# Semaphore thresholds, chain bases and transpose-bank numbering in the pipelined feed-forward block

A Trainium2 kernel in raw Bass, reviewed for correctness before it was run.

## The reference

~~~python
import numpy as np
import jax
import jax.numpy as jnp
def _softmax(x, axis=-1):
    return jax.nn.softmax(x, axis=axis)
def _gelu(x):
    return jax.nn.gelu(x, approximate=True)
def _silu(x):
    return jax.nn.silu(x)
def _sigmoid(x):
    return jax.nn.sigmoid(x)
def _layernorm(x, axis=-1, eps=1e-05):
    m = jnp.mean(x, axis=axis, keepdims=True)
    v = jnp.var(x, axis=axis, keepdims=True)
    return (x - m) / jnp.sqrt(v + eps)
def _scatter_add(tgt, idx, src, axis=0):
    return tgt.at[idx].add(src)
def _segment_sum(src, seg, n):
    return jax.ops.segment_sum(src, seg, n)
kernel_name = 'mk_seq_preln_d1_jaxref_r4_ad0c8f'
def setup_inputs(seed: int=0):
    np.random.seed(seed)
    _w = jnp.asarray
    def _L0_attn_setup():
        import jax, jax.numpy as jnp
        import numpy as np
        DT_RANK = 64
        D_STATE = 16
        def _selective_scan(u, delta, A, Bm, Cm):
            deltaA = jnp.exp(delta[..., None] * A[None, None])
            deltaB_u = delta[..., None] * Bm[:, :, None, :] * u[..., None]
            def step(h, inp):
                dA, dBu, c = inp
                h = dA * h + dBu
                y = jnp.einsum('bdn,bn->bd', h, c)
                return (h, y)
            b, l, d = u.shape
            h0 = jnp.zeros((b, d, A.shape[1]), dtype=u.dtype)
            xs = (jnp.moveaxis(deltaA, 1, 0), jnp.moveaxis(deltaB_u, 1, 0), jnp.moveaxis(Cm, 1, 0))
            _, ys = jax.lax.scan(step, h0, xs)
            return jnp.moveaxis(ys, 0, 1)
        key = jax.random.key(seed)
        ks = jax.random.split(key, 6)
        B, L, Di = (2, 512, 512)
        x = jax.random.normal(ks[0], (B, L, Di), dtype=jnp.float32)
        W_xproj = jax.random.normal(ks[1], (DT_RANK + 2 * D_STATE, Di), dtype=jnp.float32) * Di ** (-0.5)
        W_dt = jax.random.uniform(ks[2], (Di, DT_RANK), dtype=jnp.float32, minval=-DT_RANK ** (-0.5), maxval=DT_RANK ** (-0.5))
        dt = jnp.exp(jax.random.uniform(ks[3], (Di,), dtype=jnp.float32) * (np.log(0.1) - np.log(0.001)) + np.log(0.001))
        b_dt = dt + jnp.log(-jnp.expm1(-dt))
        A_log = jnp.log(jnp.broadcast_to(jnp.arange(1, D_STATE + 1, dtype=jnp.float32), (Di, D_STATE)))
        D_param = jnp.ones((Di,), dtype=jnp.float32)
        return {'x': x, 'W_xproj': W_xproj, 'W_dt': W_dt, 'b_dt': b_dt, 'A_log': A_log, 'D_param': D_param}
    _L0_attn_in = _L0_attn_setup()
    def _L0_ffn_setup():
        import jax, jax.numpy as jnp
        import numpy as np
        EPS = 1e-06
        Q_B = 128.0
        def layer_norm(x):
            mean = jnp.mean(x, axis=-1, keepdims=True)
            var = jnp.var(x, axis=-1, keepdims=True)
            return (x - mean) / jnp.sqrt(var + EPS)
        def absmax_quant(x):
            gamma = jnp.max(jnp.abs(x), axis=-1, keepdims=True)
            x_hat = jnp.clip(x * Q_B / gamma, -Q_B + EPS, Q_B - EPS)
            return x_hat * gamma / Q_B
        def ternarize_weights(w):
            gamma = jnp.mean(jnp.abs(w))
            return jnp.sign(jnp.round(w / (gamma + EPS))) * gamma
        def bitlinear(x, w):
            xn = layer_norm(x)
            x_hat = xn + jax.lax.stop_gradient(absmax_quant(xn) - xn)
            w_hat = w + jax.lax.stop_gradient(ternarize_weights(w) - w)
            return jnp.einsum('bsd,od->bso', x_hat, w_hat)
        key = jax.random.key(seed)
        k1, k2, k3 = jax.random.split(key, 3)
        B, S, D = (4, 512, 512)
        x = jax.random.normal(k1, (B, S, D), dtype=jnp.float32)
        w_fc = jax.random.normal(k2, (4 * D, D), dtype=jnp.float32) / np.sqrt(D)
        w_proj = jax.random.normal(k3, (D, 4 * D), dtype=jnp.float32) / np.sqrt(4 * D)
        return {'x': x, 'w_fc': w_fc, 'w_proj': w_proj}
    _L0_ffn_in = _L0_ffn_setup()
    _d = {'L0_attn_x': _L0_attn_in['x'], 'L0_attn_W_xproj': _L0_attn_in['W_xproj'], 'L0_attn_W_dt': _L0_attn_in['W_dt'], 'L0_attn_b_dt': _L0_attn_in['b_dt'], 'L0_attn_A_log': _L0_attn_in['A_log'], 'L0_attn_D_param': _L0_attn_in['D_param'], 'L0_ffn_w_fc': _L0_ffn_in['w_fc'], 'L0_ffn_w_proj': _L0_ffn_in['w_proj']}
    _x0 = _d['L0_attn_x']
    _d['L0_attn_x'] = jax.random.normal(jax.random.fold_in(jax.random.key(seed), 1), (4, 1024, 512), dtype=_x0.dtype)
    del _x0
    return _d
def reference(L0_attn_x, L0_attn_W_xproj, L0_attn_W_dt, L0_attn_b_dt, L0_attn_A_log, L0_attn_D_param, L0_ffn_w_fc, L0_ffn_w_proj):
    def _L0_attn_ref(x, W_xproj, W_dt, b_dt, A_log, D_param):
        import jax, jax.numpy as jnp
        import numpy as np
        DT_RANK = 64
        D_STATE = 16
        def _selective_scan(u, delta, A, Bm, Cm):
            deltaA = jnp.exp(delta[..., None] * A[None, None])
            deltaB_u = delta[..., None] * Bm[:, :, None, :] * u[..., None]
            def step(h, inp):
                dA, dBu, c = inp
                h = dA * h + dBu
                y = jnp.einsum('bdn,bn->bd', h, c)
                return (h, y)
            b, l, d = u.shape
            h0 = jnp.zeros((b, d, A.shape[1]), dtype=u.dtype)
            xs = (jnp.moveaxis(deltaA, 1, 0), jnp.moveaxis(deltaB_u, 1, 0), jnp.moveaxis(Cm, 1, 0))
            _, ys = jax.lax.scan(step, h0, xs)
            return jnp.moveaxis(ys, 0, 1)
        x_dbl = jnp.einsum('bld,ed->ble', x, W_xproj)
        dlt = x_dbl[..., :DT_RANK]
        Bm = x_dbl[..., DT_RANK:DT_RANK + D_STATE]
        Cm = x_dbl[..., DT_RANK + D_STATE:]
        delta = jax.nn.softplus(jnp.einsum('blr,dr->bld', dlt, W_dt) + b_dt)
        A = -jnp.exp(A_log.astype(jnp.float32))
        y = _selective_scan(x, delta, A, Bm, Cm)
        return y + x * D_param[None, None, :]
    def _L0_ffn_ref(x, w_fc, w_proj):
        import jax, jax.numpy as jnp
        import numpy as np
        EPS = 1e-06
        Q_B = 128.0
        def layer_norm(x):
            mean = jnp.mean(x, axis=-1, keepdims=True)
            var = jnp.var(x, axis=-1, keepdims=True)
            return (x - mean) / jnp.sqrt(var + EPS)
        def absmax_quant(x):
            gamma = jnp.max(jnp.abs(x), axis=-1, keepdims=True)
            x_hat = jnp.clip(x * Q_B / gamma, -Q_B + EPS, Q_B - EPS)
            return x_hat * gamma / Q_B
        def ternarize_weights(w):
            gamma = jnp.mean(jnp.abs(w))
            return jnp.sign(jnp.round(w / (gamma + EPS))) * gamma
        def bitlinear(x, w):
            xn = layer_norm(x)
            x_hat = xn + jax.lax.stop_gradient(absmax_quant(xn) - xn)
            w_hat = w + jax.lax.stop_gradient(ternarize_weights(w) - w)
            return jnp.einsum('bsd,od->bso', x_hat, w_hat)
        h = bitlinear(x, w_fc)
        h = jax.nn.gelu(h, approximate=False)
        return bitlinear(h, w_proj)
    x = L0_attn_x
    x = x + _L0_attn_ref(_layernorm(x, axis=-1), L0_attn_W_xproj, L0_attn_W_dt, L0_attn_b_dt, L0_attn_A_log, L0_attn_D_param)
    x = x + _L0_ffn_ref(_layernorm(x, axis=-1), L0_ffn_w_fc, L0_ffn_w_proj)
    return x
_drawn_inputs = setup_inputs
def setup_inputs(seed=0):
    import zlib
    import numpy as np
    out = dict(_drawn_inputs(seed))
    spreads = {'L0_attn_D_param': (1.0, 0.2)}
    factors = {}
    for name, (base, spread) in spreads.items():
        noise = np.random.default_rng([zlib.crc32(name.encode()), seed]).standard_normal(out[name].shape)
        drawn = base * np.exp(spread * noise) if base else spread * noise
        out[name] = jnp.asarray(drawn.astype(out[name].dtype))
    for name, factor in factors.items():
        out[name] = (out[name] * factor).astype(out[name].dtype)
    return out
~~~

## The kernel before

This version deadlocked:

~~~text
DeadlockException: Deadlock detected!
simulate(): machine quiescent with 7 timeline(s) still parked — deadlock:
  core 0 I-10000: parked on SemWait { wait: SyncWait { sync_type: semaphore, id: 155, ant_name: Some("o_full"), wait_mode: sem_ge_reg, wait_value: None, wait_reg: Some("DVE_tmp_9912") }, receive_overhead_ns: 11 }
  core 0 I-10474: parked on SemWait { wait: SyncWait { sync_type: semaphore, id: 156, ant_name: Some("res_done"), wait_mode: sem_ge_reg, wait_value: None, wait_reg: Some("SP_tmp_8125") }, receive_overhead_ns: 0 }
  core 0 I-10488: parked on DeviceAcquire { device: Engine { engine: Pool, component: WAIT_STAGE }, role: OTHER, parts: DeviceParts { mask: 65535, mode: 0 } }
  core 0 I-8342: parked on SemWait { wait: SyncWait { sync_type: semaphore, id: 160, ant_name: Some("hmax_ready"), wait_mode: sem_ge_reg, wait_value: None, wait_reg: Some("Pool_tmp_8339") }, receive_overhead_ns: 35 }
  core 0 I-8606: parked on SemWait { wait: SyncWait { sync_type: semaphore, id: 153, ant_name: Some("z_full"), wait_mode: sem_ge_reg, wait_value: None, wait_reg: Some("Activation_tmp_8603") }, receive_overhead_ns: 8 }
  core 0 I-8608: parked on DeviceAcquire { device: Engine { engine: Activation, component: WAIT_STAGE }, role: OTHER, parts: DeviceParts { mask: 65535, mode: 0 } }
  core 0 I-8948: parked on SemWait { wait: SyncWait { sync_type: semaphore, id: 156, ant_name: Some("res_done"), wait_mode: sem_ge_reg, wait_value: None, wait_reg: Some("PE_tmp_8898") }, receive_overhead_ns: 12 }
[cut]
~~~

~~~python
from contextlib import ExitStack
import concourse.bass as bass
from concourse import mybir
ALU = mybir.AluOpType
ACT = mybir.ActivationFunctionType
AX = mybir.AxisListType
F32 = mybir.dt.float32
F16 = mybir.dt.float16
P = 128
LN_EPS = 1e-5
BIT_EPS = 1e-6
QB = 128.0
def build(nc, x, wx_t, wdt_t, b_dt, a_log, d_param, w1_t, w2_t, out):
    B, L, D = x.shape
    NS = a_log.shape[2]
    R = wdt_t.shape[0]
    F = w1_t.shape[1]
    ND = D // P
    CH = 512
    NT = CH // P
    HALVES = L // CH
    STEPS = NS * ND
    FC = F // P
    NB = F // 512
    TILES = B * L // P
    XRING = 4
    xc = x.rearrange("b l d -> (b l) d").rearrange("(c a p) d -> p c a d", p=P, a=NT)
    oc = out.rearrange("b l d -> (b l) d").rearrange("(i p) d -> p i d", p=P)
    x1_dram = nc.dram_tensor("x1_dram", (B * L, D), F32).ap()
    x1c = x1_dram.rearrange("(c a p) d -> p c a d", p=P, a=NT)
    x1i = x1_dram.rearrange("(i p) d -> p i d", p=P)
    c_dram = nc.dram_tensor("c_dram", (B * HALVES, NS, CH), F32).ap()
    with ExitStack() as ctx:
        def sb(name, shape, dt=F32):
            return ctx.enter_context(nc.sbuf_tensor(name, shape, dt))
        def ps(name, shape, dt=F32):
            return ctx.enter_context(nc.psum_tensor(name, shape, dt))
        def sem(name):
            return ctx.enter_context(nc.semaphore(name))
        ident = sb("ident", [P, P])
        ones = sb("ones", [P, P])
        diag_d = sb("diag_d", [P, ND, P])
        wx = sb("wx", [P, ND, R + 2 * NS])
        wdt = sb("wdt", [R, D])
        bdt = sb("bdt", [P, ND])
        dpar = sb("dpar", [P, ND])
        neg_a = sb("neg_a", [P, ND, NS])
        w1 = sb("w1", [P, ND, F], F16)
        w2 = sb("w2", [P, FC, D], F16)
        wsum = sb("wsum", [P, 2])
        gam = sb("gam", [P, 2])
        thr = sb("thr", [P, 2])
        nthr = sb("nthr", [P, 2])
        mhalf = sb("mhalf", [P, 4])
        ln_eps = sb("ln_eps", [P, 4])
        bit_eps = sb("bit_eps", [P, 1])
        spare = sb("spare", [P, 1])
        xin = sb("xin", [P, 2, NT, D])
        s1 = sb("s1", [P, NT * D])
        ut = sb("ut", [P, ND, CH])
        delta = sb("delta", [P, 2, ND, CH])
        dut = sb("dut", [P, 2, NT, D])
        s2 = [dut[:, k].rearrange("p a d -> p (a d)") for k in range(2)]
        dc = sb("dc", [R + NS, CH])
        bt = sb("bt", [P, 2, NT, NS])
        bs = sb("bs", [P, 2, NT, D])
        da = sb("da", [P, 4, CH])
        hh = sb("hh", [P, 4, CH])
        pp = sb("pp", [P, 2, CH])
        hst = sb("hst", [P, STEPS])
        st6 = sb("st6", [P, NT, 6])
        mv = sb("mv", [P, NT, 2])
        rs = sb("rs", [P, NT])
        cb = sb("cb", [P, 2, NS * CH])
        w1_raw = cb[:, 0, :]
        w2_raw = cb[:, 1, :]
        y = ps("y", [P, NT, 512])
        dbu = ps("dbu", [P, 2, 512])
        aux = ps("aux", [P, 2, 512])
        w_in = sem("w_in")
        x_in = [sem(f"x_in{k}") for k in range(2)]
        raw_in = sem("raw_in")
        const_ready = sem("const_ready")
        id_ready = sem("id_ready")
        prep = sem("prep")
        abs_done = sem("abs_done")
        gam_psum = sem("gam_psum")
        gam_ready = sem("gam_ready")
        tern_done = sem("tern_done")
        mv_ready = sem("mv_ready")
        bn_ready = sem("bn_ready")
        ve_ready = sem("ve_ready")
        rs_ready = sem("rs_ready")
        u_ready = sem("u_ready")
        aux_full = sem("aux_full")
        aux_free = sem("aux_free")
        ut_ready = sem("ut_ready")
        dc_ready = sem("dc_ready")
        c_stored = sem("c_stored")
        cb_in = [sem(f"cb_in{k}") for k in range(2)]
        z_ready = sem("z_ready")
        absz_ready = sem("absz_ready")
        e_ready = sem("e_ready")
        l_ready = sem("l_ready")
        dchain = sem("dchain")
        du_ready = sem("du_ready")
        dut_ready = sem("dut_ready")
        skip_done = sem("skip_done")
        bs_ready = sem("bs_ready")
        btr_done = sem("btr_done")
        exp_ready = sem("exp_ready")
        scan_done = sem("scan_done")
        prod_done = sem("prod_done")
        rtr_done = sem("rtr_done")
        y_done = sem("y_done")
        x1_added = sem("x1_added")
        x1_out = sem("x1_out")
        state_saved = sem("state_saved")
        AUXN = 14
        BTR0, SCAN0, PROD0, RTR0, AUX0 = 8, 4, 4, 2, 2
        def chunk(b, h):
            return b * HALVES + h
        def carry_wait(value):
            if not isinstance(value, int):
                nc.vector.tensor_copy(spare[:, :], ones[:, 0:1])
        def batches(eng, batch):
            with eng.Fori(0, B - 1) as b:
                batch(b, True)
            batch(B - 1, False)
        with nc.Block() as block:
            @block.sync
            def _(sp):
                sp.dma_start(xin[:, 0], xc[:, 0]).then_inc(x_in[0], 16)
                sp.dma_start(wx[:, :, :], wx_t.rearrange("(a p) e -> p a e", p=P)).then_inc(w_in, 16)
                sp.dma_start(wdt[:, :], wdt_t).then_inc(w_in, 16)
                sp.dma_start(bdt[:, :], b_dt).then_inc(w_in, 16)
                sp.dma_start(dpar[:, :], d_param).then_inc(w_in, 16)
                sp.dma_start(neg_a[:, :, :], a_log).then_inc(w_in, 16)
                sp.dma_start(w1_raw, w1_t.rearrange("(a p) f -> p a f", p=P)).then_inc(raw_in, 16)
                sp.dma_start(w2_raw, w2_t.rearrange("(a p) f -> p a f", p=P)).then_inc(raw_in, 16)
                sp.dma_start(xin[:, 1], xc[:, 1]).then_inc(x_in[1], 16)
                def spread_c(b, h):
                    c = chunk(b, h)
                    sp.wait_ge(dc_ready, c + 1)
                    sp.dma_start(c_dram[bass.ds(c, 1)].rearrange("o n t -> (o n) t"), dc[R:R + NS, :]).then_inc(c_stored, 16)
                    sp.wait_ge(c_stored, c * 16 + 16)
                    if isinstance(b, int) and b == 0:
                        sp.wait_ge(tern_done, 2)
                    else:
                        sp.wait_ge(prod_done, c * STEPS + (PROD0 - STEPS))
                    sp.dma_start(cb[:, h, :], c_dram[bass.ds(c, 1)].rearrange("o n t -> (o n t)").partition_broadcast(P)).then_inc(cb_in[h], 16)
                spread_c(0, 0)
                def batch(b, more):
                    for h in range(HALVES):
                        c = chunk(b, h)
                        if h + 1 < HALVES:
                            spread_c(b, h + 1)
                        elif more:
                            spread_c(b + 1, 0)
                        sp.wait_ge(x1_added, c + 2)
                        sp.dma_start(x1c[:, bass.ds(c, 1)], xin[:, h:h + 1]).then_inc(x1_out, 16)
                        if more:
                            sp.wait_ge(x1_out, c * 16 + 16)
                            sp.dma_start(xin[:, h:h + 1], xc[:, bass.ds(c + 2, 1)]).then_inc(x_in[h], 16)
                batches(sp, batch)
                sp.wait_ge(x1_out, 16 * B * HALVES)
            @block.gpsimd
            def _(pool):
                nc.gpsimd.memset(ident[:, :], 0.0).then_inc(id_ready, 1)
                nc.gpsimd.memset(ones[:, :], 1.0).then_inc(id_ready, 1)
                nc.gpsimd.memset(mhalf[:, :], -0.5).then_inc(const_ready, 1)
                nc.gpsimd.memset(ln_eps[:, :], LN_EPS).then_inc(const_ready, 1)
                nc.gpsimd.memset(bit_eps[:, :], BIT_EPS).then_inc(const_ready, 1)
                pool.wait_ge(id_ready, 2)
                nc.gpsimd.affine_select(out=ident[:, :], in_=ident[:, :], compare_op=ALU.not_equal, fill=1.0,
                                        base=0, pattern=[[-1, P]], channel_multiplier=1).then_inc(id_ready, 1)
                pool.wait_ge(const_ready, 3)
                def rstd(c):
                    pool.wait_ge(mv_ready, c + 1)
                    nc.gpsimd.tensor_tensor(rs[:, :], mv[:, :, 1], ln_eps[:, :], ALU.add).then_inc(ve_ready, 1)
                    pool.wait_ge(ve_ready, c + 1)
                    nc.gpsimd.tensor_tensor(rs[:, :], rs[:, :], mhalf[:, :], ALU.pow).then_inc(rs_ready, 1)
                def du(c, h):
                    pool.wait_ge(dchain, c * 4 + 4)
                    nc.gpsimd.tensor_tensor(s1[:, :], delta[:, h].rearrange("p a t -> p (a t)"),
                                            ut[:, :, :].rearrange("p a t -> p (a t)"), ALU.mult).then_inc(du_ready, 1)
                rstd(0)
                du(0, 0)
                pool.sem_inc(prod_done, PROD0)
                def batch(b, more):
                    for h in range(HALVES):
                        c = chunk(b, h)
                        nxt = h + 1 < HALVES or more
                        pool.wait_ge(cb_in[h], b * 16 + 16)
                        for s in range(STEPS):
                            if nxt and s == 7:
                                rstd(c + 1)
                            if nxt and s == 50:
                                du(c + 1, 1 - h)
                            n = s // ND
                            pool.wait_ge(scan_done, c * STEPS + (SCAN0 + s + 1))
                            if h + 1 < HALVES:
                                nc.gpsimd.tensor_tensor(hst[:, s:s + 1], hh[:, s % 4, CH - 1:CH], ones[:, 0:1],
                                                        ALU.mult).then_inc(state_saved, 1)
                            pool.wait_ge(rtr_done, c * STEPS + (s + 1))
                            nc.gpsimd.tensor_tensor(pp[:, s % 2], hh[:, s % 4], cb[:, h, n * CH:(n + 1) * CH],
                                                    ALU.mult).then_inc(prod_done, 1)
                batches(pool, batch)
            @block.scalar
            def _(act):
                act.wait_ge(w_in, 5 * 16)
                nc.scalar.activation(neg_a[:, :, :], neg_a[:, :, :], ACT.Exp).then_inc(prep, 1)
                act.wait_ge(raw_in, 32)
                nc.scalar.activation(w1[:, :, :].rearrange("p a f -> p (a f)"), w1_raw, ACT.Abs,
                                     accum_out=wsum[:, 0:1]).then_inc(abs_done, 1)
                act.sem_inc(aux_free, AUX0)
                def evac(k, dst, src, ready, **kw):
                    act.wait_ge(aux_full, k + 1)
                    nc.scalar.activation(dst, src, ACT.Identity, **kw).then_inc(aux_free, 1)
                def chained(c, k):
                    act.wait_ge(aux_free, c * AUXN + (AUX0 + k))
                def evac_ut(c):
                    act.wait_ge(skip_done, c + 1)
                    for a in range(ND):
                        act.wait_ge(aux_full, c * AUXN + (a + 1))
                        nc.scalar.activation(ut[:, a], aux[:, a % 2], ACT.Copy).then_inc(aux_free, 1)
                def evac_proj(c, h):
                    act.wait_ge(aux_full, c * AUXN + 5)
                    if not (isinstance(c, int) and c == 0):
                        act.wait_ge(c_stored, c * 16)
                    nc.scalar.activation(dc[:, :], aux[0:R + NS, 0], ACT.Copy).then_inc(aux_free, 1)
                    act.wait_ge(aux_free, c * AUXN + (AUX0 + 5))
                    act.sem_inc(dc_ready, 1)
                    act.wait_ge(aux_full, c * AUXN + 6)
                    nc.scalar.activation(bt[:, h], aux[:, 1, 0:NT * NS].rearrange("p (a n) -> p a n", a=NT),
                                         ACT.Copy).then_inc(aux_free, 1)
                def evac_z(c, h):
                    for a in range(ND):
                        act.wait_ge(aux_full, c * AUXN + (7 + a))
                        nc.scalar.activation(delta[:, h, a], aux[:, a % 2], ACT.Identity,
                                             bias=bdt[:, a:a + 1]).then_inc(aux_free, 1)
                def softplus_parts(c, h):
                    act.wait_ge(aux_free, c * AUXN + (AUX0 + 10))
                    nc.scalar.activation(s2[h], delta[:, h].rearrange("p a t -> p (a t)"), ACT.Abs).then_inc(absz_ready, 1)
                    act.wait_ge(absz_ready, c + 1)
                    nc.scalar.activation(s1[:, :], s2[h], ACT.Exp, scale=-1.0).then_inc(e_ready, 1)
                    act.wait_ge(e_ready, c + 1)
                    nc.scalar.activation(s2[h], s1[:, :], ACT.Ln, bias=1.0).then_inc(l_ready, 1)
                def evac_dut(c, h):
                    for a in range(NT):
                        act.wait_ge(aux_full, c * AUXN + (11 + a))
                        nc.scalar.activation(dut[:, h, a], aux[:, a % 2], ACT.Copy).then_inc(aux_free, 1)
                evac_ut(0)
                evac_proj(0, 0)
                evac_z(0, 0)
                softplus_parts(0, 0)
                evac_dut(0, 0)
                def batch(b, more):
                    for h in range(HALVES):
                        c = chunk(b, h)
                        nxt = h + 1 < HALVES or more
                        act.wait_ge(aux_free, c * AUXN + (AUX0 + AUXN))
                        for s in range(STEPS):
                            n, a = divmod(s, ND)
                            if nxt and s == 16:
                                evac_ut(c + 1)
                            if nxt and s == 24:
                                evac_proj(c + 1, 1 - h)
                            if nxt and s == 30:
                                evac_z(c + 1, 1 - h)
                            if nxt and s == 38:
                                softplus_parts(c + 1, 1 - h)
                            if nxt and s == 58:
                                evac_dut(c + 1, 1 - h)
                            if a == 0:
                                act.wait_ge(btr_done, c * STEPS + (s + BTR0 - 4))
                                for t in range(NT):
                                    i = nc.scalar.activation(bs[:, n % 2, t], dut[:, h, t], ACT.Copy,
                                                             scale=bt[:, h, t, n:n + 1])
                                i.then_inc(bs_ready, 1)
                            act.wait_ge(scan_done, c * STEPS + (s + 1))
                            nc.scalar.activation(da[:, s % 4], delta[:, h, a], ACT.Exp,
                                                 scale=neg_a[:, a, n:n + 1]).then_inc(exp_ready, 1)
                act.wait_ge(prep, 2)
                batches(act, batch)
            @block.tensor
            def _(pe):
                pe.wait_ge(id_ready, 3)
                pe.wait_ge(w_in, 5 * 16)
                pe.wait_ge(abs_done, 2)
                nc.tensor.matmul(y[:, 0, 0:2], ones[:, :], wsum[:, :], start=True, stop=True).then_inc(gam_psum, 1)
                pe.sem_inc(rtr_done, RTR0)
                pe.sem_inc(btr_done, BTR0)
                pe.sem_inc(skip_done, 1)
                def make_ut(c):
                    pe.wait_ge(u_ready, c + 1)
                    for a in range(ND):
                        pe.wait_ge(aux_free, c * AUXN + (a + 1))
                        for t in range(NT):
                            i = nc.tensor.transpose(aux[:, a % 2, t * P:(t + 1) * P],
                                                    s1[:, t * D + a * P:t * D + (a + 1) * P], ident[:, :])
                        i.then_inc(aux_full, 1)
                def project(c):
                    pe.wait_ge(aux_free, c * AUXN + (AUX0 + 4))
                    for a in range(ND):
                        i = nc.tensor.matmul(aux[0:R + NS, 0], wx[:, a, 0:R + NS], ut[:, a], start=(a == 0), stop=(a == ND - 1))
                    i.then_inc(aux_full, 1)
                    for t in range(NT):
                        for a in range(ND):
                            i = nc.tensor.matmul(aux[:, 1, t * NS:(t + 1) * NS], ut[:, a, t * P:(t + 1) * P],
                                                 wx[:, a, R + NS:R + 2 * NS], start=(a == 0), stop=(a == ND - 1))
                    i.then_inc(aux_full, 1)
                def make_z(c):
                    for a in range(ND):
                        pe.wait_ge(aux_free, c * AUXN + (7 + a))
                        nc.tensor.matmul(aux[:, a % 2], wdt[:, a * P:(a + 1) * P], dc[0:R, :],
                                         start=True, stop=True).then_inc(aux_full, 1)
                def make_dut(c):
                    pe.wait_ge(du_ready, c + 1)
                    for t in range(NT):
                        pe.wait_ge(aux_free, c * AUXN + (11 + t))
                        for a in range(ND):
                            i = nc.tensor.transpose(aux[:, t % 2, a * P:(a + 1) * P],
                                                    s1[:, a * CH + t * P:a * CH + (t + 1) * P], ident[:, :])
                        i.then_inc(aux_full, 1)
                make_ut(0)
                project(0)
                make_z(0)
                make_dut(0)
                pe.wait_ge(prep, 3)
                pe.wait_ge(gam_ready, 1)
                def batch(b, more):
                    for h in range(HALVES):
                        c = chunk(b, h)
                        nxt = h + 1 < HALVES or more
                        def spread_b(s):
                            n, a = divmod(s, ND)
                            pe.wait_ge(bs_ready, c * NS + (n + 1))
                            pe.wait_ge(scan_done, c * STEPS + (SCAN0 + s - 1))
                            for t in range(NT):
                                i = nc.tensor.transpose(dbu[:, s % 2, t * P:(t + 1) * P],
                                                        bs[:, n % 2, t, a * P:(a + 1) * P], ident[:, :])
                            i.then_inc(btr_done, 1)
                        def skip():
                            pe.wait_ge(x1_added, c + 1)
                            for t in range(NT):
                                for a in range(ND):
                                    i = nc.tensor.matmul(y[:, t, a * P:(a + 1) * P], ut[:, a, t * P:(t + 1) * P],
                                                         diag_d[:, a], start=(a == 0), stop=False, skip_group_check=True)
                            i.then_inc(skip_done, 1)
                        def gather(s):
                            n, a = divmod(s, ND)
                            pe.wait_ge(prod_done, c * STEPS + (PROD0 + s + 1))
                            for t in range(NT):
                                i = nc.tensor.matmul(y[:, t, a * P:(a + 1) * P], pp[:, s % 2, t * P:(t + 1) * P],
                                                     ident[:, :], is_transpose=True, start=False,
                                                     stop=(s == STEPS - 1), skip_group_check=True)
                            i.then_inc(rtr_done, 1)
                        for s in range(STEPS):
                            spread_b(s)
                            if s == 2:
                                skip()
                            if s >= 2:
                                gather(s - 2)
                            if nxt and s == 14:
                                make_ut(c + 1)
                            if nxt and s == 22:
                                project(c + 1)
                            if nxt and s == 28:
                                make_z(c + 1)
                            if nxt and s == 56:
                                make_dut(c + 1)
                        gather(STEPS - 2)
                        gather(STEPS - 1)
                        pe.wait_ge(rtr_done, c * STEPS + (RTR0 + STEPS))
                        pe.sem_inc(y_done, 1)
                batches(pe, batch)
            @block.vector
            def _(dve):
                def stats(c, h):
                    dve.wait_ge(x_in[h], c * 8 + (16 - 8 * h))
                    if not (isinstance(c, int) and c == 0):
                        dve.wait_ge(u_ready, c)
                    for t in range(NT):
                        i = nc.vector.bn_stats(st6[:, t], xin[:, h, t])
                    i.then_inc(bn_ready, 1)
                    dve.wait_ge(bn_ready, c + 1)
                    carry_wait(c)
                    for t in range(NT):
                        i = nc.vector.bn_aggr(mv[:, t], st6[:, t])
                    i.then_inc(mv_ready, 1)
                def normalise(c, h):
                    dve.wait_ge(rs_ready, c + 1)
                    if not (isinstance(c, int) and c == 0):
                        dve.wait_ge(aux_full, c * AUXN)
                    for t in range(NT):
                        i = nc.vector.tensor_scalar(s1[:, t * D:(t + 1) * D], xin[:, h, t], mv[:, t, 0:1], rs[:, t:t + 1],
                                                    ALU.subtract, ALU.mult)
                    i.then_inc(u_ready, 1)
                def softplus(c, h):
                    z = delta[:, h].rearrange("p a t -> p (a t)")
                    dve.wait_ge(l_ready, c + 1)
                    nc.vector.scalar_tensor_tensor(z, z, 0.0, s2[h], ALU.max, ALU.add).then_inc(dchain, 1)
                    dve.wait_ge(dchain, c * 4 + 1)
                    nc.vector.tensor_scalar(s2[h], s1[:, :], 1.0, 1.0, ALU.add, ALU.subtract).then_inc(dchain, 1)
                    dve.wait_ge(dchain, c * 4 + 2)
                    nc.vector.tensor_tensor(s2[h], s1[:, :], s2[h], ALU.subtract).then_inc(dchain, 1)
                    dve.wait_ge(dchain, c * 4 + 3)
                    nc.vector.tensor_tensor(z, z, s2[h], ALU.add).then_inc(dchain, 1)
                stats(0, 0)
                normalise(0, 0)
                dve.wait_ge(raw_in, 32)
                nc.vector.tensor_reduce(wsum[:, 1:2], w2_raw, AX.X, ALU.add, apply_absolute_value=True).then_inc(abs_done, 1)
                softplus(0, 0)
                dve.wait_ge(prep, 1)
                nc.vector.tensor_scalar(neg_a[:, :, :], neg_a[:, :, :], -1.0, None, ALU.mult).then_inc(prep, 1)
                for a in range(ND):
                    i = nc.vector.tensor_scalar(diag_d[:, a], ident[:, :], dpar[:, a:a + 1], None, ALU.mult)
                i.then_inc(prep, 1)
                dve.wait_ge(gam_psum, 1)
                nc.vector.tensor_scalar(gam[:, :], y[:, 0, 0:2], 1.0 / (D * F), None, ALU.mult).then_inc(gam_ready, 1)
                dve.wait_ge(gam_ready, 1)
                nc.vector.tensor_scalar(thr[:, :], gam[:, :], BIT_EPS, 0.5, ALU.add, ALU.mult).then_inc(gam_ready, 1)
                dve.wait_ge(gam_ready, 2)
                nc.vector.tensor_scalar(nthr[:, :], thr[:, :], -1.0, None, ALU.mult).then_inc(gam_ready, 1)
                dve.wait_ge(gam_ready, 3)
                for k, (raw, w) in enumerate(((w1_raw, w1), (w2_raw, w2))):
                    wf = w[:, :, :].rearrange("p a f -> p (a f)")
                    nc.vector.tensor_scalar(wf, raw, nthr[:, k:k + 1], None, ALU.is_lt).then_inc(gam_ready, 1)
                    dve.wait_ge(gam_ready, 4 + k)
                    nc.vector.scalar_tensor_tensor(wf, raw, thr[:, k:k + 1], wf, ALU.is_gt, ALU.subtract).then_inc(tern_done, 1)
                dve.sem_inc(scan_done, SCAN0)
                dve.sem_inc(x1_added, 1)
                def batch(b, more):
                    for h in range(HALVES):
                        c = chunk(b, h)
                        nxt = h + 1 < HALVES or more
                        def add_x(cc, hx):
                            dve.wait_ge(y_done, cc + 1)
                            for t in range(NT):
                                i = nc.vector.tensor_tensor(xin[:, hx, t], y[:, t], xin[:, hx, t], ALU.add)
                            i.then_inc(x1_added, 1)
                        for s in range(STEPS):
                            if h > 0 and s == 2:
                                add_x(c - 1, h - 1)
                            if nxt and s == 4:
                                stats(c + 1, 1 - h)
                            if nxt and s == 10:
                                normalise(c + 1, 1 - h)
                            if nxt and s == 44:
                                softplus(c + 1, 1 - h)
                            dve.wait_ge(exp_ready, c * STEPS + (s + 1))
                            dve.wait_ge(btr_done, c * STEPS + (BTR0 + s + 1))
                            dve.wait_ge(prod_done, c * STEPS + (s + 1))
                            if h > 0:
                                dve.wait_ge(state_saved, b * STEPS + (s + 1))
                            nc.vector.tensor_tensor_scan(hh[:, s % 4], da[:, s % 4], dbu[:, s % 2],
                                                         hst[:, s:s + 1] if h > 0 else 0.0,
                                                         ALU.mult, ALU.add).then_inc(scan_done, 1)
                    add_x(chunk(b, HALVES - 1), HALVES - 1)
                batches(dve, batch)
        fb = cb[:, 0, :]
        fc = cb[:, 1, :]
        hb = fb.rearrange("p (r f) -> p r f", r=4)[:, 0:2, :]
        xt = fb[:, 2 * F:2 * F + XRING * D].rearrange("p (r d) -> p r d", r=XRING)
        xq = fb[:, 3 * F:3 * F + 2 * D].rearrange("p (r d) -> p r d", r=2)
        hi = fc[:, 0:F].bitcast(F16).rearrange("p (r f) -> p r f", r=2)
        lo = fc[:, F:2 * F].bitcast(F16).rearrange("p (r f) -> p r f", r=2)
        xhi = fc[:, 2 * F:2 * F + D].bitcast(F16).rearrange("p (r d) -> p r d", r=2)
        xlo = fc[:, 3 * F:3 * F + D].bitcast(F16).rearrange("p (r d) -> p r d", r=2)
        tiny = sb("tiny", [P, 4, 24])
        hst6 = sb("hst6", [P, NB, 6])
        xst6 = sb("xst6", [P, 6])
        tb = dbu
        ob = aux
        xt_in = [sem(f"xt_in{k}") for k in range(XRING)]
        out_done = sem("out_done")
        chain = sem("chain")
        pchain = sem("pchain")
        xq_ready = sem("xq_ready")
        hq_ready = sem("hq_ready")
        t_full = sem("t_full")
        hi_done = sem("hi_done")
        lo_done = sem("lo_done")
        z_full = sem("z_full")
        gelu_done = sem("gelu_done")
        o_full = sem("o_full")
        res_done = sem("res_done")
        sx_ready = sem("sx_ready")
        sh_ready = sem("sh_ready")
        xmax_ready = sem("xmax_ready")
        hmax_ready = sem("hmax_ready")
        TPT = 1 + FC // 4
        G = 4
        XM, HM, XA, HA = 0, 5, 10, 12
        with nc.Block() as block:
            def groups(eng, slot):
                with eng.Fori(0, TILES // G - 1) as g:
                    for j in range(G):
                        slot(g * G + j, j, 3)
                for j in range(G):
                    slot(TILES - G + j, j, G - 1 - j)
            @block.sync
            def _(sp):
                for i in range(XRING):
                    sp.dma_start(xt[:, i:i + 1], x1i[:, i:i + 1]).then_inc(xt_in[i], 16)
                def slot(i, j, left):
                    sp.wait_ge(res_done, i + 1)
                    sp.dma_start(oc[:, bass.ds(i, 1)], xt[:, j:j + 1]).then_inc(out_done, 16)
                    if not isinstance(i, int):
                        sp.wait_ge(out_done, i * 16 + 16)
                        sp.dma_start(xt[:, j:j + 1], x1i[:, bass.ds(i + XRING, 1)]).then_inc(xt_in[j], 16)
                groups(sp, slot)
                sp.wait_ge(out_done, 16 * TILES)
            def t_of_x(i):
                return i if isinstance(i, int) and i < 2 else (i - 2) * TPT + 2 + TPT - 1
            def t_of_h(i, k):
                return i * TPT + 2 + k
            @block.gpsimd
            def _(pool):
                count = [0]
                def link(ins, base):
                    count[0] += 1
                    ins.then_inc(pchain, 1)
                    pool.wait_ge(pchain, base + count[0])
                def scale_x(i, j, base, n):
                    count[0] = n
                    t = tiny[:, j]
                    pool.wait_ge(xmax_ready, i + 1)
                    var, r, q = t[:, XM + 1:XM + 2], t[:, 14:15], t[:, 15:16]
                    link(nc.gpsimd.tensor_tensor(r, var, ln_eps[:, 0:1], ALU.add), base)
                    link(nc.gpsimd.tensor_tensor(r, r, mhalf[:, 0:1], ALU.pow), base)
                    link(nc.gpsimd.tensor_tensor(q, r, r, ALU.mult), base)
                    link(nc.gpsimd.tensor_tensor(q, q, var, ALU.mult), base)
                    link(nc.gpsimd.tensor_tensor(q, q, bit_eps[:, :], ALU.add), base)
                    link(nc.gpsimd.tensor_tensor(q, q, mhalf[:, 0:1], ALU.pow), base)
                    link(nc.gpsimd.tensor_tensor(r, r, q, ALU.mult), base)
                    link(nc.gpsimd.tensor_tensor(r, r, t[:, XM + 2:XM + 3], ALU.mult), base)
                    nc.gpsimd.tensor_tensor(t[:, 16:17], r, gam[:, 0:1], ALU.mult).then_inc(sx_ready, 1)
                    return count[0]
                def scale_h(i, j, base, n):
                    count[0] = n
                    t = tiny[:, j]
                    pool.wait_ge(hmax_ready, i + 1)
                    r = t[:, 17:18]
                    link(nc.gpsimd.tensor_tensor(r, t[:, HM + 1:HM + 2], bit_eps[:, :], ALU.add), base)
                    link(nc.gpsimd.tensor_tensor(r, r, mhalf[:, 0:1], ALU.pow), base)
                    link(nc.gpsimd.tensor_tensor(r, r, t[:, HM + 2:HM + 3], ALU.mult), base)
                    nc.gpsimd.tensor_tensor(t[:, 18:19], r, gam[:, 1:2], ALU.mult).then_inc(sh_ready, 1)
                    return count[0]
                n = 0
                for i in range(3):
                    n = scale_x(i, i, 0, n)
                n0 = scale_h(0, 0, 0, n)
                def slot(i, j, left):
                    base = i * 11 + n0
                    n = 0
                    if left > 0:
                        n = scale_h(i + 1, (j + 1) % G, base, n)
                    if left > 2:
                        scale_x(i + 3, (j + 3) % G, base, n)
                groups(pool, slot)
            @block.scalar
            def _(act):
                def gelus(i, j):
                    act.wait_ge(sx_ready, i + 1)
                    for k in range(NB):
                        act.wait_ge(z_full, i * NB + (k + 1))
                        nc.scalar.activation(hb[:, j % 2, k * 512:(k + 1) * 512], y[:, k], ACT.Gelu,
                                             scale=tiny[:, j, 16:17]).then_inc(gelu_done, 1)
                def hi_x(i, j):
                    act.wait_ge(t_full, t_of_x(i) + 1)
                    nc.scalar.activation(xhi[:, j % 2], tb[:, bank_x[i] if isinstance(i, int) and i < 2 else (TPT - 1 + j) % 2],
                                         ACT.Copy).then_inc(hi_done, 1)
                bank_x = {0: 0, 1: 1}
                hi_x(0, 0)
                gelus(0, 0)
                hi_x(1, 1)
                gelus(1, 1)
                def slot(i, j, left):
                    for k in range(FC // 4):
                        act.wait_ge(t_full, t_of_h(i, k) + 1)
                        nc.scalar.activation(hi[:, j % 2, k * 512:(k + 1) * 512], tb[:, (j * TPT + k) % 2],
                                             ACT.Copy).then_inc(hi_done, 1)
                    if left > 1:
                        act.wait_ge(t_full, t_of_h(i, TPT - 1) + 1)
                        nc.scalar.activation(xhi[:, j % 2], tb[:, (j * TPT + TPT - 1) % 2], ACT.Copy).then_inc(hi_done, 1)
                        gelus(i + 2, (j + 2) % G)
                groups(act, slot)
            @block.tensor
            def _(pe):
                pe.wait_ge(x1_added, B * HALVES + 1)
                def z(i, j):
                    pe.wait_ge(lo_done, t_of_x(i) + 1)
                    pe.wait_ge(hi_done, t_of_x(i) + 1)
                    for k in range(NB):
                        if not (isinstance(i, int) and i == 0):
                            pe.wait_ge(gelu_done, (i - 1) * NB + (k + 1))
                        for w, part in enumerate((xhi, xlo)):
                            for a in range(ND):
                                m = nc.tensor.matmul(y[:, k], part[:, j % 2, a * P:(a + 1) * P], w1[:, a, k * 512:(k + 1) * 512],
                                                     start=(w == 0 and a == 0), stop=(w == 1 and a == ND - 1))
                        m.then_inc(z_full, 1)
                def transpose_x(i, j, bank):
                    pe.wait_ge(xq_ready, i + 1)
                    for a in range(ND):
                        m = nc.tensor.transpose(tb[:, bank, a * P:(a + 1) * P], xq[:, j % 2, a * P:(a + 1) * P], ident[:, :])
                    m.then_inc(t_full, 1)
                transpose_x(0, 0, 0)
                transpose_x(1, 1, 1)
                z(0, 0)
                z(1, 1)
                def slot(i, j, left):
                    pe.wait_ge(hq_ready, i + 1)
                    for k in range(FC // 4):
                        pe.wait_ge(hi_done, t_of_h(i, k) - 1)
                        pe.wait_ge(lo_done, t_of_h(i, k) - 1)
                        for a in range(4):
                            q = k * 4 + a
                            m = nc.tensor.transpose(tb[:, (j * TPT + k) % 2, a * P:(a + 1) * P],
                                                    hb[:, j % 2, q * P:(q + 1) * P], ident[:, :])
                        m.then_inc(t_full, 1)
                    if left > 1:
                        pe.wait_ge(hi_done, t_of_h(i, TPT - 1) - 1)
                        pe.wait_ge(lo_done, t_of_h(i, TPT - 1) - 1)
                        transpose_x(i + 2, j, (j * TPT + TPT - 1) % 2)
                    if not (isinstance(i, int) and i < 2):
                        pe.wait_ge(res_done, i - 1 + 2)
                    for k in range(FC // 4):
                        pe.wait_ge(hi_done, t_of_h(i, k) + 1)
                        pe.wait_ge(lo_done, t_of_h(i, k) + 1)
                        for w, part in enumerate((hi, lo)):
                            for a in range(4):
                                q = k * 4 + a
                                m = nc.tensor.matmul(ob[:, j % 2], part[:, j % 2, q * P:(q + 1) * P], w2[:, q],
                                                     start=(k == 0 and w == 0 and a == 0),
                                                     stop=(k == FC // 4 - 1 and w == 1 and a == 3))
                    m.then_inc(o_full, 1)
                    if left > 1:
                        z(i + 2, j + 2)
                groups(pe, slot)
            @block.vector
            def _(dve):
                count = [0]
                def link(ins, base, aggregate=False):
                    count[0] += 1
                    ins.then_inc(chain, 1)
                    dve.wait_ge(chain, base + count[0])
                    if aggregate:
                        carry_wait(base)
                def quantise_x(i, j, base, n):
                    count[0] = n
                    t = tiny[:, j]
                    dve.wait_ge(xt_in[j], i * 4 + (16 - 4 * j))
                    xs = xt[:, j]
                    q = xq[:, j % 2]
                    link(nc.vector.bn_stats(xst6[:, :], xs), base, True)
                    link(nc.vector.bn_aggr(t[:, XM:XM + 2], xst6[:, :]), base)
                    if not (isinstance(i, int) and i < 2):
                        dve.wait_ge(t_full, t_of_x(i - 2) + 1 if not isinstance(i, int) or i > 3 else t_of_x(i - 2) + 1)
                    link(nc.vector.tensor_scalar(q, xs, t[:, XM:XM + 1], None, ALU.subtract), base)
                    link(nc.vector.tensor_reduce(t[:, XM + 3:XM + 4], q, AX.X, ALU.max, apply_absolute_value=True), base)
                    count[0] += 1
                    nc.vector.tensor_scalar(t[:, XM + 2:XM + 3], t[:, XM + 3:XM + 4], 1.0 / QB, None,
                                            ALU.mult).then_inc(xmax_ready, 1)
                    count[0] -= 1
                    dve.wait_ge(xmax_ready, i + 1)
                    link(nc.vector.reciprocal(t[:, XM + 4:XM + 5], t[:, XM + 2:XM + 3]), base)
                    nc.vector.tensor_scalar(q, q, t[:, XM + 4:XM + 5], QB, ALU.mult, ALU.min).then_inc(xq_ready, 1)
                    return count[0]
                def quantise_h(i, j, base, n):
                    count[0] = n
                    t = tiny[:, j]
                    h = hb[:, j % 2]
                    for k in range(NB):
                        dve.wait_ge(gelu_done, i * NB + (k + 1))
                        ins = nc.vector.bn_stats(hst6[:, k], h[:, k * 512:(k + 1) * 512])
                    link(ins, base, True)
                    link(nc.vector.bn_aggr(t[:, HM:HM + 2], hst6[:, :, :].rearrange("p a s -> p (a s)")), base)
                    link(nc.vector.tensor_scalar(h, h, t[:, HM:HM + 1], None, ALU.subtract), base)
                    link(nc.vector.tensor_reduce(t[:, HM + 3:HM + 4], h, AX.X, ALU.max, apply_absolute_value=True), base)
                    nc.vector.tensor_scalar(t[:, HM + 2:HM + 3], t[:, HM + 3:HM + 4], 1.0 / QB, None,
                                            ALU.mult).then_inc(hmax_ready, 1)
                    dve.wait_ge(hmax_ready, i + 1)
                    link(nc.vector.reciprocal(t[:, HM + 4:HM + 5], t[:, HM + 2:HM + 3]), base)
                    nc.vector.tensor_scalar(h, h, t[:, HM + 4:HM + 5], QB, ALU.mult, ALU.min).then_inc(hq_ready, 1)
                    return count[0]
                def low_part(k, bank, hi_part, lo_part):
                    dve.wait_ge(hi_done, k + 1)
                    nc.vector.scalar_tensor_tensor(lo_part, tb[:, bank], -QB, hi_part, ALU.max, ALU.subtract).then_inc(lo_done, 1)
                n = 0
                n = quantise_x(0, 0, 0, n)
                n = quantise_x(1, 1, 0, n)
                low_part(0, 0, xhi[:, 0], xlo[:, 0])
                low_part(1, 1, xhi[:, 1], xlo[:, 1])
                n = quantise_x(2, 2, 0, n)
                n0 = quantise_h(0, 0, 0, n)
                def slot(i, j, left):
                    base = i * 10 + n0
                    n = 0
                    for k in range(FC // 4):
                        low_part(t_of_h(i, k), (j * TPT + k) % 2, hi[:, j % 2, k * 512:(k + 1) * 512],
                                 lo[:, j % 2, k * 512:(k + 1) * 512])
                    if left > 1:
                        low_part(t_of_h(i, TPT - 1), (j * TPT + TPT - 1) % 2, xhi[:, j % 2], xlo[:, j % 2])
                    if left > 0:
                        n = quantise_h(i + 1, (j + 1) % G, base, n)
                    if left > 2:
                        quantise_x(i + 3, (j + 3) % G, base, n)
                    dve.wait_ge(o_full, i + 1)
                    dve.wait_ge(sh_ready, i + 1)
                    nc.vector.scalar_tensor_tensor(xt[:, j], ob[:, j % 2], tiny[:, j, 18:19], xt[:, j],
                                                   ALU.mult, ALU.add).then_inc(res_done, 1)
                groups(dve, slot)
def kernel(L0_attn_x, L0_attn_W_xproj, L0_attn_W_dt, L0_attn_b_dt, L0_attn_A_log, L0_attn_D_param,
           L0_ffn_w_fc, L0_ffn_w_proj):
    import numpy as np
    import concourse.bacc as bacc
    from concourse.bass_utils import run_bass_kernel_spmd as run
    wx = np.asarray(L0_attn_W_xproj)
    ns = np.asarray(L0_attn_A_log).shape[1]
    r = wx.shape[0] - 2 * ns
    wx_t = np.ascontiguousarray(np.concatenate([wx[:r], wx[r + ns:], wx[r:r + ns]], axis=0).T)
    arrays = {
        "x": np.ascontiguousarray(L0_attn_x),
        "wx_t": wx_t,
        "wdt_t": np.ascontiguousarray(np.asarray(L0_attn_W_dt).T),
        "b_dt": np.ascontiguousarray(np.asarray(L0_attn_b_dt).reshape(-1, P).T),
        "a_log": np.ascontiguousarray(np.asarray(L0_attn_A_log).reshape(-1, P, ns).transpose(1, 0, 2)),
        "d_param": np.ascontiguousarray(np.asarray(L0_attn_D_param).reshape(-1, P).T),
        "w1_t": np.ascontiguousarray(np.asarray(L0_ffn_w_fc).T),
        "w2_t": np.ascontiguousarray(np.asarray(L0_ffn_w_proj).T),
    }
    nc = bacc.Bacc("TRN2", target_bir_lowering=False, num_devices=1)
    args = [nc.dram_tensor(f"in_{k}", a.shape, mybir.dt.from_np(a.dtype), kind="ExternalInput").ap()
            for k, a in arrays.items()]
    out = nc.dram_tensor("out", arrays["x"].shape, F32, kind="ExternalOutput").ap()
    build(nc, *args, out)
    result = run(nc, [{f"in_{k}": a for k, a in arrays.items()}], core_ids=[0])
    return result.results[0]["out"]
~~~

## The change

The second block runs 32 token tiles through a software pipeline: a Fori of seven groups of four, then four unrolled tail slots. The change seeds `res_done` with `RES0 = 2`, so the output-bank wait has the same form for every tile and asks for the residual of two tiles earlier. It also corrects the running counts in the tail, where some slots do less work: the transpose index and bank of the last tile, and the chain bases on Vector and GPSIMD.

~~~diff
--- before.py
+++ after.py
@@ -491,8 +491,9 @@
         xmax_ready = sem("xmax_ready")
         hmax_ready = sem("hmax_ready")
         TPT = 1 + FC // 4
         G = 4
+        RES0 = 2
         XM, HM, XA, HA = 0, 5, 10, 12
         with nc.Block() as block:
             def groups(eng, slot):
                 with eng.Fori(0, TILES // G - 1) as g:
@@ -504,9 +505,9 @@
             def _(sp):
                 for i in range(XRING):
                     sp.dma_start(xt[:, i:i + 1], x1i[:, i:i + 1]).then_inc(xt_in[i], 16)
                 def slot(i, j, left):
-                    sp.wait_ge(res_done, i + 1)
+                    sp.wait_ge(res_done, i + (RES0 + 1))
                     sp.dma_start(oc[:, bass.ds(i, 1)], xt[:, j:j + 1]).then_inc(out_done, 16)
                     if not isinstance(i, int):
                         sp.wait_ge(out_done, i * 16 + 16)
                         sp.dma_start(xt[:, j:j + 1], x1i[:, bass.ds(i + XRING, 1)]).then_inc(xt_in[j], 16)
@@ -514,9 +515,11 @@
                 sp.wait_ge(out_done, 16 * TILES)
             def t_of_x(i):
                 return i if isinstance(i, int) and i < 2 else (i - 2) * TPT + 2 + TPT - 1
             def t_of_h(i, k):
-                return i * TPT + 2 + k
+                return i * TPT + (2 + k - (isinstance(i, int) and i == TILES - 1))
+            def bank_of_h(i, j, k):
+                return (j * TPT + k - (isinstance(i, int) and i == TILES - 1)) % 2
             @block.gpsimd
             def _(pool):
                 count = [0]
                 def link(ins, base):
@@ -552,9 +555,9 @@
                 for i in range(3):
                     n = scale_x(i, i, 0, n)
                 n0 = scale_h(0, 0, 0, n)
                 def slot(i, j, left):
-                    base = i * 11 + n0
+                    base = i * 11 + (n0 - 8 * max(0, 2 - left))
                     n = 0
                     if left > 0:
                         n = scale_h(i + 1, (j + 1) % G, base, n)
                     if left > 2:
@@ -579,13 +582,13 @@
                 gelus(1, 1)
                 def slot(i, j, left):
                     for k in range(FC // 4):
                         act.wait_ge(t_full, t_of_h(i, k) + 1)
-                        nc.scalar.activation(hi[:, j % 2, k * 512:(k + 1) * 512], tb[:, (j * TPT + k) % 2],
+                        nc.scalar.activation(hi[:, j % 2, k * 512:(k + 1) * 512], tb[:, bank_of_h(i, j, k)],
                                              ACT.Copy).then_inc(hi_done, 1)
                     if left > 1:
                         act.wait_ge(t_full, t_of_h(i, TPT - 1) + 1)
-                        nc.scalar.activation(xhi[:, j % 2], tb[:, (j * TPT + TPT - 1) % 2], ACT.Copy).then_inc(hi_done, 1)
+                        nc.scalar.activation(xhi[:, j % 2], tb[:, bank_of_h(i, j, TPT - 1)], ACT.Copy).then_inc(hi_done, 1)
                         gelus(i + 2, (j + 2) % G)
                 groups(act, slot)
             @block.tensor
             def _(pe):
@@ -616,17 +619,16 @@
                         pe.wait_ge(hi_done, t_of_h(i, k) - 1)
                         pe.wait_ge(lo_done, t_of_h(i, k) - 1)
                         for a in range(4):
                             q = k * 4 + a
-                            m = nc.tensor.transpose(tb[:, (j * TPT + k) % 2, a * P:(a + 1) * P],
+                            m = nc.tensor.transpose(tb[:, bank_of_h(i, j, k), a * P:(a + 1) * P],
                                                     hb[:, j % 2, q * P:(q + 1) * P], ident[:, :])
                         m.then_inc(t_full, 1)
                     if left > 1:
                         pe.wait_ge(hi_done, t_of_h(i, TPT - 1) - 1)
                         pe.wait_ge(lo_done, t_of_h(i, TPT - 1) - 1)
-                        transpose_x(i + 2, j, (j * TPT + TPT - 1) % 2)
-                    if not (isinstance(i, int) and i < 2):
-                        pe.wait_ge(res_done, i - 1 + 2)
+                        transpose_x(i + 2, j, bank_of_h(i, j, TPT - 1))
+                    pe.wait_ge(res_done, i + (RES0 - 1))
                     for k in range(FC // 4):
                         pe.wait_ge(hi_done, t_of_h(i, k) + 1)
                         pe.wait_ge(lo_done, t_of_h(i, k) + 1)
                         for w, part in enumerate((hi, lo)):
@@ -688,22 +690,23 @@
                 def low_part(k, bank, hi_part, lo_part):
                     dve.wait_ge(hi_done, k + 1)
                     nc.vector.scalar_tensor_tensor(lo_part, tb[:, bank], -QB, hi_part, ALU.max, ALU.subtract).then_inc(lo_done, 1)
                 n = 0
+                dve.sem_inc(res_done, RES0)
                 n = quantise_x(0, 0, 0, n)
                 n = quantise_x(1, 1, 0, n)
                 low_part(0, 0, xhi[:, 0], xlo[:, 0])
                 low_part(1, 1, xhi[:, 1], xlo[:, 1])
                 n = quantise_x(2, 2, 0, n)
                 n0 = quantise_h(0, 0, 0, n)
                 def slot(i, j, left):
-                    base = i * 10 + n0
+                    base = i * 10 + (n0 - 5 * max(0, 2 - left))
                     n = 0
                     for k in range(FC // 4):
-                        low_part(t_of_h(i, k), (j * TPT + k) % 2, hi[:, j % 2, k * 512:(k + 1) * 512],
+                        low_part(t_of_h(i, k), bank_of_h(i, j, k), hi[:, j % 2, k * 512:(k + 1) * 512],
                                  lo[:, j % 2, k * 512:(k + 1) * 512])
                     if left > 1:
-                        low_part(t_of_h(i, TPT - 1), (j * TPT + TPT - 1) % 2, xhi[:, j % 2], xlo[:, j % 2])
+                        low_part(t_of_h(i, TPT - 1), bank_of_h(i, j, TPT - 1), xhi[:, j % 2], xlo[:, j % 2])
                     if left > 0:
                         n = quantise_h(i + 1, (j + 1) % G, base, n)
                     if left > 2:
                         quantise_x(i + 3, (j + 3) % G, base, n)
~~~

## The check

The check is the build for the chip, then a run in the instruction-level simulator with its race detector on. The run must end, and the outputs must be finite and agree with the reference within bounds. The ways it can end:

A. it passes
B. a data race: two accesses to the same memory (SBUF, PSUM or DRAM) that nothing orders, a PSUM bank conflict among them
C. a semaphore race: a wait that different increments can meet, or an increment or clear that is not ordered with a wait and can change what the wait sees
D. deadlock or hang: instructions wait on each other for ever, whether the build finds the cycle, the simulator stops, or the run times out
E. NaN or inf turns up in an output or on the way
F. wrong values: finite, but they differ from the reference by more than the check allows
G. a read of memory that was never written or still holds another tile's data, or an access out of bounds
H. the build refuses the kernel: no space, an operand or instruction that the hardware rules do not allow, or a check of the builder such as low-precision accumulation
I. the chip stops the program with an error

## The review, before the run

Sizes: TILES=32, FC=16, NB=4, TPT=5, G=4. The loop covers i=0..27 with left=3; the tail covers 28..31 with left=3,2,1,0.

**`res_done`.**
- The old PE wait asked for i+1 residuals before tile i's own output, so tile 0 blocked. This fits the report: PE on `res_done`, Vector on `o_full`.
- Vector now adds 2 first. PE waits `i + (RES0 - 1)`, meaning i-1 residuals done. Tile i-2 has therefore left `ob[:, j % 2]`, which is the reuse distance.
- SP waits `i + (RES0 + 1)`, so residual i is done. The last threshold is 34 and the final count is 2+32=34.
- Only Vector increments this semaphore.

**Transpose index.**
- Indices 0 and 1 are the two preamble transposes. Each slot adds 5 through i=29; i=30 adds 4 because left=1.
- Tile 30 uses 152..155. Tile 31 uses 157+k-1 = 156..159.
- The bank must be index mod 2. `bank_of_h(31,3,k)` is (15+k-1)%2 = k%2, which matches.
- PE, ScalarE and Vector all use the two helpers. Reuse waits `hi_done`/`lo_done >= t-1`, so t-2 has been read by both.

**Chains.**
- Vector: 5 links per quantise call, n0=20, 10 per full slot. Slot 29 starts at 310 and adds 5; slot 30's base is 300+20-5=315.
- GPSIMD: 8+3 links, n0=27. Slot 29 starts at 346 and adds 3; slot 30's base is 330+27-8=349.
- Slot 31 adds no links.

**Deadlock walk.**
- Slot i on PE needs `hq_ready` i+1 and `xq_ready` i+3, both produced in Vector slot i-1 or the preamble.
- Vector's `quantise_h(i+1)` needs Z(i+1), issued in PE slot i-1.
- `quantise_x(i+3)` needs the load that SP issues after residual i-1.
- For i=0 the register form of `t_of_x(1)` gives -5+6=1, which is correct. The old run had Vector parked on `o_full`, after that wait in slot 0. No cycle found.

**Buffers.**
- `xq`: rewritten only after `t_full` passes `t_of_x(i-2)`.
- `hb`: `gelus(i + 2, ...)` follows ScalarE's wait on the fourth transpose of tile i.
- `hi`/`lo`: tile i+2's transposes follow `hq_ready` i+3. That comes after residual i, which waited on `o_full` i+1, so the tile-i matmuls are finished.
- `xhi`/`xlo`: the transpose of x(i+2) follows Z(i) on PE, and ScalarE also waited on `z_full` for tile i.
- `y`: Z waits on `gelu_done` per bank; the first use waits for `x1_added` 9.
- `tiny`: four slots. Vector's rewrite at i+4 follows `gelu_done` of i+2, which implies `sx_ready` i+3. Field 18 is read by residual i before `hmax_ready` i+5.
- `xt`: store, full `out_done` wait, then load. The `xt_in` threshold is 16m+16 with one load in flight.
- PSUM: `y` 4 banks, `dbu` 2, `aux` 2. Concurrent engines are on different banks.

**Semaphore races.** The new pipeline semaphores each have one incrementing engine. The unwaited tail stores are covered by the final wait for 512.

**Build.** Operand forms are unchanged. `isinstance(...) and ...` yields False for register indices, so the folded constants stay plain integers.

**Numerics.** The two layer norms fold into one scale. The clip limit 128-1e-6 rounds to 128 in fp32. The hi/lo fp16 split keeps the activation precision, and the ternary thresholds match sign(round). The residual is `ob*sh + xt`.

**First block.** It ran to its end before. Its counts hold: 14 `aux_full` per chunk, and `hh`/`da` reused at distance four. Its values were never compared. `gather` relies on an fp32 transpose adding into PSUM with start=False. The Trainium skill's PSUM page denies accumulation only for 1- and 2-byte transposes and says an fp32 transpose sets the written bit. The seed is a matmul, so the bits are set.

**Least trust:** the accumulating transpose in `gather`, because no line here proves it. Within the change itself, the tail slots 30 and 31 deserve the closest look, and their numbers close.

Chances: A 79, B 5, C 2, D 3, E 1, F 7, G 1, H 1, I 1.

Forecast: A.

## The result

The version passed the check.

## Why

**The output-bank wait.** In PE's old slot, `pe.wait_ge(res_done, i - 1 + 2)` stood before the `ob` matmuls and their `m.then_inc(o_full, 1)`. In Vector's slot, `dve.wait_ge(o_full, i + 1)` stands before the residual that ends in `.then_inc(res_done, 1)`.

PE therefore waited for tile i's residual, while that residual waited for PE's matmuls on tile i. The guard `isinstance(i, int) and i < 2` could not help, because tiles 0 and 1 run inside the Fori, where `i` is a register.

The earlier run shows this pair: PE parked on `res_done`, Vector on `o_full`. ScalarE on `z_full` and GPSIMD on `hmax_ready` fit as followers of a stop in PE's slot 0.

**The seed.** `dve.sem_inc(res_done, RES0)` adds 2, and `pe.wait_ge(res_done, i + (RES0 - 1))` asks for i-1 residuals. Residual i-2 is then done, and it was the last reader of `ob[:, j % 2]`. At i=0 and i=1 the thresholds are 1 and 2, which the seed alone meets.

SP moved with it to `i + (RES0 + 1)`. Had SP kept `i + 1`, the seed would have let it store tile 0 before its residual was added (not run).

**Transpose numbers.** Two preamble transposes and five for each of slots 0 to 29 make 152. Slot 30 has `left=1` and adds four, so tile 31 starts at 156. `t_of_h` gives 31*5 + 2 + k - 1 = 156 + k.

Under the old 157 + k, ScalarE would have waited for `t_full` 158 with 157 reached, and PE at k=1 for `hi_done` 157 with 156 reached. That is a hang (not run; the old version stopped earlier).

**Bank.** Index 155 lies in bank 1. `bank_of_h(31, 3, 0)` is (15 - 1) % 2 = 0, so the banks keep alternating, and the `t - 1` waits free the right one. Correcting the number but leaving the bank at 15 % 2 = 1 would have put transpose 156 into the bank of 155, which the `t - 1` waits do not cover; its safety would have rested on other waits, such as PE's waits for `hi_done` and `lo_done` 156 before the `ob` matmuls of slot 30 (not run). Inside the loop four slots advance the index by 20, which is even, so `j` alone fixes the bank.

**Chain bases.**
- Vector: n0 is 20, and slots 0 to 28 add 290, so slot 29 starts at 310 and adds 5. Slot 30's base is 300 + 20 - 5 = 315.
- GPSIMD: n0 is 27, slot 29 starts at 346 and adds 3. Slot 30's base is 330 + 27 - 8 = 349.

The old bases there were 320 and 357. With the rest corrected, either one would have made its engine wait for its own increments, which could never reach the threshold (not run).

**Reuse elsewhere.** `hi` and `lo` of tile i+2 follow `hq_ready` i+3, which Vector raises after residual i, itself behind `o_full` i+1. `xt` is loaded again only after the full `out_done` count.

**What the evidence does not settle.** The two runs differ by the whole change, so the pass does not show each tail correction to be needed. For the index and the chain bases that rests on the counts above; for the bank alone no failure is shown. The pass shows that `gather`'s accumulating transpose gives acceptable values in the simulator, and no more.

## On a chip

The simulator pass leaves open whether `gather`'s fp32 transpose with `is_transpose=True, start=False` adds into PSUM on silicon. The Trainium skill's page "PSUM — Partial Sum Buffer" rules out accumulation for transposes of 1- and 2-byte elements and says that an fp32 transpose sets the written bit, but does not say outright that it adds. No chip run is shown.

## The review in hindsight

The forecast was right. The deciding step was to count the last slots with real numbers: tile 31 at 156..159, Vector's base 315 and GPSIMD's 349 at slot 30. Those are the places where a change that fixes only the reported deadlock would have failed next.

The review also read `res_done` from both sides, "PE waits `i + (RES0 - 1)`" and "SP waits `i + (RES0 + 1)`". That closed the danger that a seed satisfies a second waiter too soon.

Its evaluation of the register form of `t_of_x(1)` as -5+6=1 closed another place where an integer guard does not apply inside the loop. It put its least trust in the accumulating transpose of `gather`. The simulator accepted that, and the doubt remains fair for a chip. No real flaw shows.

## What to carry to other kernels

When a semaphore is seeded so that the first trips need no special case, recompute every waiter on it, because the seed shifts them all. A guard on an integer index does nothing for trips that run in a hardware loop, where the index is a register. Where tail slots do less work, recount each running threshold and each bank parity from the last full slot on: a threshold that the count never reaches hangs, and a parity that is off can reuse a bank whose readers the nearby wait does not cover. A reported deadlock shows only the first stop, so trace the same counters to the end of the program.
